# A change to a kernel

A Trainium2 kernel in raw Bass. Each change is traced through the code before it is run; then its result is given, and at the end why.

## The inputs

From the reference program:

~~~python
kernel_name = 'mk_seq_postln_d2_jaxref_r8_32e182'
~~~

The reference program's inputs, by name, type and shape:

~~~text
L0_attn_x: float32 [4, 1024, 128]
L0_attn_qkv_w: float32 [128, 384]
L0_attn_qkv_b: float32 [384]
L0_attn_out_w: float32 [128, 128]
L0_attn_out_b: float32 [128]
L0_attn_g_attn: float32 [128]
L0_attn_b_attn: float32 [128]
L0_attn_g1: float32 [128]
L0_attn_b1: float32 [128]
L0_attn_g2: float32 [128]
L0_attn_b2: float32 [128]
L0_attn_w_ctx: float32 [128, 128]
L0_attn_w_x: float32 [128, 128]
L0_attn_b_inl: float32 [128]
L0_attn_ff_w1: float32 [128, 512]
L0_attn_ff_b1: float32 [512]
L0_attn_ff_w2: float32 [512, 128]
L0_attn_ff_b2: float32 [128]
L0_ffn_weight: float32 [128, 128]
L0_ffn_disha: float32 [64, 128]
L1_attn_Wqkv: float32 [128, 384]
L1_attn_bqkv: float32 [384]
L1_attn_Wout: float32 [128, 128]
L1_attn_bout: float32 [128]
L1_ffn_W1: float32 [128, 512]
L1_ffn_b1: float32 [512]
L1_ffn_W2: float32 [512, 128]
L1_ffn_b2: float32 [128]
~~~

## The kernel

This version passes the check below. Parts that the changes do not touch are left out, as marked.

~~~python
import concourse.bass as bass
from concourse import mybir
from contextlib import ExitStack
F32 = mybir.dt.float32
BF16 = mybir.dt.bfloat16
ALU = mybir.AluOpType
ACT = mybir.ActivationFunctionType
AX_X = mybir.AxisListType.X
P = 128
B, SEQ, D = 4, 1024, 128
H, HD = 16, 8
FF = 512
ITERS = 8
DT = 0.1
EPS = 1e-5
TOK = B * SEQ
TILES = TOK // P
BANK = 512
CH = 512
CT = CH // P
NCH = 4
NLOOP = TOK // (CH * NCH)
# ... lines 23 to 25 left out
PARTS = 3
MROW = NPROD * HD
ROWS = 64
GH = 4
PAIRS = GH // 2
NG = H // GH
QT = SEQ // P
QH = SEQ // CH
NGRP = B * NG
NPER = NGRP * QH
# ... lines 36 to 41 stand in the diff
        if out and part == order[j - 1] + 1:
            out[-1][2] += 1
        else:
            out.append([j, part, 1])
    return out
LOADS = 2 * 16 * (len(part_runs(QPART)) + len(part_runs(KPART)))
W_AT = {}
_at = 0
for _n, _w in (("q0", D), ("k0", D), ("v0", D), ("o0", D), ("ctx", D), ("x", D), ("f1", FF), ("f2", FF),
# ... lines 51 to 58 left out
def chunk_tiles(it, c):
    return bass.ds((it * NCH + c) * CT, CT)
# ... lines 61 to 66 left out
        for n, at in enumerate(range(0, keys, BANK)):
# ... lines 68 to 75 left out
def stage_semaphores(nc, ctx, prefix, taken):
    def sem(n):
        taken.append(ctx.enter_context(nc.semaphore(f"{prefix}_{n}")))
        return taken[-1]
    return sem
def retire(nc, taken):
    with nc.Block() as block:
        @block.sync
        def _(sp):
            for s in taken:
                sp.sem_clear(s)
def load_group(sp, scr, slots, loaded, g):
    b, u = divmod(g, NG)
    for side, order in enumerate((QPART, KPART)):
        for j, part, n in part_runs(order):
            heads = scr[side][part * HD:(part + n) * HD, u * GH:(u + 1) * GH, b * SEQ:(b + 1) * SEQ]\
                .rearrange("d (h two) t -> two d h t", two=2)
            for par in range(2):
                sp.dma_start(slots[side][u][ROWS * par + j * HD:ROWS * par + (j + n) * HD, :, :], heads[par])\
                    .then_inc(loaded[u], 16)
def attention_order(NU, m_ends, k_ends, step_last):
# ... lines 97 to 100 left out
    at = {}
# ... lines 102 to 107 left out
    for m, last in enumerate(step_last):
        first = last if m == 0 or step_last[m - 1] == last - 1 else last - 1
        if first == last:
            put(last + 2, ("weigh", m, 0, 1))
        else:
            put(last + 2, ("weigh", m, 0, 2))
            put(last + 3, ("weigh", m, 1, 2))
    for q in range(NPER):
        put(m_ends[q] - ahead, ("split", q))
        put(m_ends[q] - 1 - ahead + 4, ("turn_max", q))
        put(k_ends[q] + 3, ("evacuate", q))
        put(k_ends[q] + 4, ("turn_out", q))
# ... lines 120 to 126 stand in the diff
    assert len(kunits) == NU
    u_ends = [max(k for k, x in enumerate(units) if x[0] == qh) + 1 for qh in range(QH)]
    s_ends = [max(k for k, x in enumerate(kunits) if steps[x[0]][0] == qh) + 1 for qh in range(QH)]
    m_ends = [g * NU + e for g in range(NGRP) for e in u_ends]
    k_ends = [g * NU + e for g in range(NGRP) for e in s_ends]
    step_end = [max(k for k, x in enumerate(kunits) if x[0] == n) for n in range(NS)]
    step_last = [g * NU + e for g in range(NGRP) for e in step_end]
    first_of = [min(n for n, s in enumerate(steps) if s[0] == qh) for qh in range(QH)]
    last_of = [max(n for n, s in enumerate(steps) if s[0] == qh) for qh in range(QH)]
    diagonal = [causal and kt * P >= qh * CH for qh, kt, _ in steps]
    ND = sum(diagonal)
    PRING = 4
    RING = 3
    MCOLS = GH * CT
    order = attention_order(NU, m_ends, k_ends, step_last)
    ring = [e for e in order if e[0] in ("key", "max", "turn_max", "turn_out")]
# ... lines 143 to 146 left out
    with ExitStack() as ctx:
        def sb(n, shape, dt):
            return ctx.enter_context(nc.sbuf_tensor(f"{name}_{n}", shape, dt))
        sem = stage_semaphores(nc, ctx, name, taken)
# ... lines 151 to 155 left out
        rest = sb("rest", [P, MCOLS], F32)
        parts = [sb(f"parts{i}", [P, 3, MCOLS], BF16) for i in range(2)]
# ... lines 158 to 160 left out
        ps = ctx.enter_context(nc.psum_tensor(f"{name}_ps", [P, 8 * BANK], F32))
# ... lines 162 to 165 left out
        max_rows = [sem(f"max_rows{i}") for i in range(4)]
        (scored, reduced, keyed, exped, masked, weighed, evacuated, out_turned, recips, normed, max_split, split_part,
         max_turned, max_copied, max_stored, v_clear, v_ready, cleared, joined) = (sem(n) for n in (
# ... lines 169 to 171 left out
        @block.sync
        def _(sp):
            def put_max(q):
                g, qh = divmod(q, QH)
                sp.wait_ge(max_copied, q + 1)
                sp.dma_start(scr_m[q, :, :], msp[q % 2][:, :]).then_inc(max_stored, 16)
                sp.wait_ge(max_stored, 16 * (q + 1))
                mine = scr_m[q, :, :].rearrange("(s h two t) c -> two s h t c", s=3, two=2, t=CT)
# ... lines 180 to 187 stand in the diff
                    if g:
                        sp.wait_ge(keyed, g * NU + 1)
                    load_group(sp, scr, slots, loaded, g + 3)
                elif entry[0] == "turn_max":
                    put_max(entry[1])
        @block.gpsimd
        def _(pool):
            def values(g):
                b, u = divmod(g, NG)
                if g >= 2:
                    pool.wait_ge(weighed, NS * (g - 1))
                pool.tensor_copy(vs[g % 2][:, :, :, 0:HD],
                                 v_tm[:, b * QT:(b + 1) * QT, u * GH * HD:(u + 1) * GH * HD]
                                 .rearrange("p t (h d) -> p t h d", d=HD)).then_inc(v_ready, 1)
            def split(q):
                flat, to = negm[q % 2].rearrange("p h t -> p (h t)"), parts[q % 2]
# ... lines 204 to 387 left out
    def __init__(self, ctx, nc, taken, name, roots):
        def sb(n, shape):
            return ctx.enter_context(nc.sbuf_tensor(f"{name}_{n}", shape, F32))
        sem = stage_semaphores(nc, ctx, name, taken)
        self.eps, self.neg_half = roots
        self.bst, self.mv = sb("bst", [P, NCH, CT, 6]), sb("mv", [P, NCH, CT, 2])
        self.ve, self.rs = sb("ve", [P, NCH, CT]), sb("rs", [P, NCH, CT])
        self.stats_in, self.mean_var, self.eps_added, self.rooted, self.done = (
            sem(n) for n in ("stats_in", "mean_var", "eps_added", "rooted", "done"))
    def on_vector(self, dve, n0, before, src, dst):
        def stats(c):
            for t in range(CT):
                last = dve.bn_stats(self.bst[:, c, t, :], src(c)[:, t, :])
            last.then_inc(self.stats_in, 1)
# ... lines 402 to 405 left out
        def scale(c):
            dve.wait_ge(self.rooted, n0 + c + 1)
            for t in range(CT):
                last = dve.tensor_scalar(dst(c)[:, t, :], src(c)[:, t, :], self.mv[:, c, t, 0:1],
                                         self.rs[:, c, t:t + 1], ALU.subtract, ALU.mult)
            last.then_inc(self.done, 1)
# ... lines 412 to 424 left out
    def root(self, pool, n, c):
        pool.wait_ge(self.mean_var, n + 1)
        pool.tensor_tensor(self.ve[:, c, :], self.mv[:, c, :, 1], self.eps[:, 0:CT], ALU.add)\
            .then_inc(self.eps_added, 1)
        pool.wait_ge(self.eps_added, n + 1)
        pool.tensor_tensor(self.rs[:, c, :], self.ve[:, c, :], self.neg_half[:, 0:CT], ALU.pow)\
            .then_inc(self.rooted, 1)
def turn(pe, bank, src, ident):
    for t in range(CT):
        last = pe.transpose(bank[:, t * P:(t + 1) * P], src[:, t * P:(t + 1) * P], ident)
    return last
def tokens_out(pe, bank, src, weight):
    for t in range(CT):
        last = pe.matmul(bank[:, t * P:(t + 1) * P], src[:, t * P:(t + 1) * P], weight, start=True, stop=True)
    return last
class Qkv:
    def __init__(self, ctx, nc, taken, name, wq, wk, wv, bq, bk, bv, scr, slots, loaded, written, v_tm, x32, part):
        sem = stage_semaphores(nc, ctx, name, taken)
        self.w, self.wv = (wq, wk), wv
        self.b, self.bv, self.scr, self.v_tm, self.x32 = (bq, bk), bv, scr, v_tm, x32
        self.part, self.slots, self.loaded, self.written = part, slots, loaded, written
        self.mm = [sem("q_mm"), sem("k_mm")]
        self.ev = [sem("q_ev"), sem("k_ev")]
        self.first = [sem("q_first"), sem("k_first")]
        self.rest1 = [sem("q_rest1"), sem("k_rest1")]
        self.second = [sem("q_second"), sem("k_second")]
        self.parted = [sem("q_parted"), sem("k_parted")]
        self.v_mm, self.v_ev = sem("v_mm"), sem("v_ev")
# ... lines 453 to 484 left out
    def rest(self, eng, s, it):
        for c in range(NCH):
            eng.wait_ge(self.first[s], NCH * it + c + 1)
            eng.tensor_tensor(self.x32[s][:, c, :], self.x32[s][:, c, :], self.part[s][:, c, 0, :], ALU.subtract)\
                .then_inc(self.rest1[s], 1)
        for c in range(NCH):
            eng.wait_ge(self.second[s], NCH * it + c + 1)
            eng.tensor_tensor(self.part[s][:, c, 2, :], self.x32[s][:, c, :], self.part[s][:, c, 1, :],
                              ALU.subtract).then_inc(self.parted[s], 1)
    def values(self, dve, it, bank):
        for c in range(NCH):
            dve.wait_ge(self.v_mm, NCH * it + c + 1)
            dve.tensor_tensor(self.v_tm[:, chunk_tiles(it, c), :], bank[4 + c].rearrange("p (t f) -> p t f", f=P),
                              self.bv.unsqueeze(1).to_broadcast([P, CT, P]), ALU.add).then_inc(self.v_ev, 1)
# ... lines 499 to 515 left out
def rows(t):
    return t.rearrange("p (t f) -> p t f", f=P)
def banks(ps):
    return [ps[:, n * BANK:(n + 1) * BANK] for n in range(8)]
def first_stage(nc, taken, W, C, R, scr, slots, loaded, written, x_in, x_tm, v_tm, ident, roots):
    with ExitStack() as ctx:
        def sb(n, shape=(P, NCH, CH), dt=F32):
            return ctx.enter_context(nc.sbuf_tensor(f"a_{n}", list(shape), dt))
        sem = stage_semaphores(nc, ctx, "a", taken)
        part = [sb(f"part{i}", (P, NCH, PARTS, CH), BF16) for i in range(2)]
        n_tm, xT, q32, k32 = sb("n_tm"), sb("xT"), sb("q32"), sb("k32")
        bank = banks(ctx.enter_context(nc.psum_tensor("a_ps", [P, 8 * BANK], F32)))
        ln = Norm(ctx, nc, taken, "a_ln", roots)
        qkv = Qkv(ctx, nc, taken, "a_qkv", W("q0"), W("k0"), W("v0"), C("bq0"), C("bk0"), R("bv0"),
# ... lines 530 to 533 left out
        def _(sp):
            qkv.on_sync(sp)
        @block.gpsimd
        def _(pool):
# ... lines 538 to 543 left out
        def _(act):
# ... lines 545 to 553 left out
        def _(dve):
            dve.sem_inc(qkv.v_ev, FREE)
            dve.sem_inc(qkv.parted[0], FREE)
            with dve.Fori(0, NLOOP) as it:
                def before(c):
                    dve.wait_ge(x_in[c * CH // SEQ], 16 * (it + 1))
                ln.on_vector(dve, NCH * it, before, lambda c: x_tm[:, chunk_tiles(it, c), :],
                             lambda c: rows(n_tm[:, c, :]))
                qkv.values(dve, it, bank)
                qkv.rest(dve, 0, it)
        @block.tensor
        def _(pe):
            with pe.Fori(0, NLOOP) as it:
                for c in range(NCH):
                    pe.wait_ge(ln.done, NCH * it + c + 1)
# ... lines 569 to 796 stand in the diff
            return ctx.enter_context(nc.sbuf_tensor(f"e_{n}", list(shape), dt))
        sem = stage_semaphores(nc, ctx, "e", taken)
        xb, x1, y3, yb, hT, x4, y4 = (sb(n) for n in "xb x1 y3 yb hT x4 y4".split())
        at, aT = hh = sb("at_hh0"), sb("aT_hh1")
        bank = banks(ctx.enter_context(nc.psum_tensor("e_ps", [P, 8 * BANK], F32)))
        ln5, ln6 = (Norm(ctx, nc, taken, f"e_ln{i}", roots) for i in (5, 6))
        (at_ready, at_turned, aT_ready, o_mm, xb_ready, x1_ready, yb_ready, y3_turned, hT_ready, f_mm, relued, d_mm,
         x4_ready) = (sem(n) for n in ("at_ready at_turned aT_ready o_mm xb_ready x1_ready yb_ready y3_turned "
                                       "hT_ready f_mm relued d_mm x4_ready").split())
        stored = [sem(f"stored{c}") for c in range(NCH)]
        block = ctx.enter_context(nc.Block())
        @block.sync
        def _(sp):
            for c in range(NCH):
                sp.sem_inc(stored[c], FREE)
# ... lines 812 to 819 left out
        def _(pool):
# ... lines 821 to 859 left out
            def norm(ln, n0, before, src, dst):
                ln.on_vector(dve, n0, before, lambda c: rows(src[:, c, :]), lambda c: rows(dst[:, c, :]))
# ... lines 862 to 879 left out
        def _(pe):
            pe.sem_inc(d_mm, FREE)
            with pe.Fori(0, NLOOP) as it:
# ... lines 883 to 894 left out
                def down(c):
                    pe.wait_ge(relued, FREE + 4 * (n0 + c) + 4)
                    for i in range(CT):
                        for j in range(4):
                            last = pe.matmul(bank[c][:, i * P:(i + 1) * P], hh[c % 2][:, j, i * P:(i + 1) * P],
                                             W("g2")[:, j * P:(j + 1) * P], start=j == 0, stop=j == 3)
                    last.then_inc(d_mm, 1)
# ... lines 902 to 912 left out
def two_layer_kernel(nc, x, w_pack, c_pack, r_pack, out):
    scr = [nc.dram_tensor(f"scr_{n}", [PARTS * HD, H, TOK], BF16, kind="Internal").ap() for n in ("q0", "k0", "q1", "k1")]
    scr_m = [nc.dram_tensor(f"scr_m{i}", [NPER, 3 * GH * CT, P], BF16, kind="Internal").ap() for i in range(2)]
    with ExitStack() as ctx:
        def sb(n, shape, dt=F32):
            return ctx.enter_context(nc.sbuf_tensor(n, shape, dt))
        def sem(n):
            return ctx.enter_context(nc.semaphore(n))
        def words(t):
            return t.rearrange("p h t -> p (h t)").bitcast(F32)
        x_tm = sb("x_tm", [P, TILES, D])
        v_tm = sb("v_tm", [P, TILES, D])
        attn_tm = sb("attn_tm", [P, TILES, D])
        w_sb = sb("w_sb", [P, W_COLS])
# ... lines 927 to 939 stand in the diff
        def C(n):
# ... lines 941 to 948 stand in the diff
        W_FIRST = 3 * D
        with nc.Block() as block:
            @block.sync
            def _(sp):
                for b in range(B):
                    if b >= len(x_in):
                        sp.wait_ge(x_in[b % len(x_in)], 16 * (b // len(x_in)))
                    sp.dma_start(x_tm[:, b * QT:(b + 1) * QT, :],
                                 x[b, :, :].rearrange("(n p) d -> p n d", p=P)).then_inc(x_in[b % len(x_in)], 16)
                sp.dma_start(w_sb[:, W_FIRST:], w_pack[:, W_FIRST:]).then_inc(w_in, 16)
                sp.wait_ge(cut_out, 2)
                sp.wait_ge(id_ready, 1)
                for par in range(2):
                    for j in range(2):
                        for to, of in ((mask2, mask_neg), (id2, ident_bf)):
                            sp.dma_start(to[ROWS * par:ROWS * (par + 1), j, :], of[ROWS * j:ROWS * (j + 1), :])\
                                .then_inc(halved, 16)
                sp.wait_ge(halved, 8 * 16)
            @block.scalar
            def _(act):
# ... lines 969 to 975 left out
            def _(pool):
                pool.memset(ident[:, :], 0.0).then_inc(blank, 1)
                pool.memset(mask_neg[:, :], 0.0).then_inc(blank, 1)
                pool.memset(roots[0][:, :], EPS)
                pool.memset(roots[1][:, :], -0.5)
                pool.wait_ge(blank, 2)
                pool.affine_select(out=ident[:, :], in_=ident[:, :], compare_op=ALU.not_equal, fill=1.0, base=0,
                                   pattern=[[-1, P]], channel_multiplier=1).then_inc(cut_out, 1)
                pool.affine_select(out=mask_neg[:, :], in_=mask_neg[:, :], compare_op=ALU.is_ge, fill=-3.0e38, base=0,
                                   pattern=[[-1, P]], channel_multiplier=1).then_inc(cut_out, 1)
            @block.vector
            def _(dve):
                for u in range(NG):
                    dve.memset(words(slots[1][u][:, :, :]), BF16_ONES)
                dve.wait_ge(cut_out, 1)
# ... lines 991 to 1008 stand in the diff
    import numpy as np
    import concourse.bacc as bacc
    from concourse import mybir as mb
    from concourse.bass_utils import run_bass_kernel_spmd
    a = {n: np.asarray(v) for n, v in inputs.items()}
    def by_dim(w):
        return w.reshape(w.shape[:-1] + (H, HD)).swapaxes(-1, -2).reshape(w.shape)
    def parts0(w):
# ... lines 1017 to 1030 left out
    bq1, bk1, bv1 = parts1(a["L1_attn_bqkv"])
# ... lines 1032 to 1038 left out
    for name, v in (("x", a["L0_attn_x"]), ("w_pack", w_pack), ("c_pack", c_pack), ("r_pack", r_pack)):
        v = np.ascontiguousarray(v)
        arrays[f"in_{name}"] = v
        args.append(nc.dram_tensor(f"in_{name}", v.shape, mb.dt.from_np(v.dtype), kind="ExternalInput").ap())
    args.append(nc.dram_tensor("out_0", (B, SEQ, D), mb.dt.float32, kind="ExternalOutput").ap())
# ... lines 1044 to 1046 left out
~~~

## The check

Each version is built for the chip and then run in the instruction-level simulator with its race detector on. The run must end, and the outputs must be finite and agree with the reference within bounds. A version can fail by a data race, a semaphore race, a deadlock, NaN or inf, wrong values, a read of memory that it has not written, or a refusal by the build. The simulator fills memory that was never written with NaN and refuses most reads of bytes that still belong to an earlier tile.

## Change 1, to the kernel above

~~~diff
--- before.py
+++ after.py
@@ -36,6 +36,7 @@
 SCALE = 1.0 / float(HD) ** 0.5
 BF16_ONES = 1.0 + 0x3F80 / 2 ** 23
 FREE = 1
+LAG = 5
 def part_runs(order):
     out = []
     for j, part in enumerate(order):
@@ -120,7 +121,7 @@
     kinds = ("split", "key", "max", "weigh", "evacuate", "turn_max", "turn_out")
     out = [e for t in sorted(at) for e in sorted(at[t], key=lambda e: (kinds.index(e[0]), e[1:]))]
     return out
-def attention(nc, taken, name, causal, scr, scr_m, slots, loaded, written, v_tm, attn_tm, ident, mask2, id2, ident_bf):
+def attention(nc, taken, name, causal, scr, scr_m, slots, loaded, written, written_all, v_tm, attn_tm, ident, mask2, id2, ident_bf):
     steps, units = key_steps(causal), max_units(causal)
     kunits = key_units(steps)
     NS, NU = len(steps), len(units)
@@ -180,8 +181,8 @@
                 for par in range(2):
                     dst = Qs[g % NG][ROWS * par + MROW:ROWS * par + MROW + 3, :, qh * CH:(qh + 1) * CH]
                     sp.dma_start(dst.rearrange("p h (t c) -> p h t c", c=P), mine[par]).then_inc(max_rows[q % 4], 16)
-            for c in range(NCH):
-                sp.wait_ge(written[c], 2 * 16 * NLOOP + FREE)
+            for s in written:
+                sp.wait_ge(s, written_all)
             for entry in order:
                 if entry[0] == "key" and entry[1] % NU == 0 and entry[1] // NU + 3 < NGRP:
                     g = entry[1] // NU
@@ -569,228 +570,291 @@
                     pe.wait_ge(qkv.ev[1], FREE + NCH * it)
                     turn(pe, bank[c], n_tm[:, c, :], ident).then_inc(n_turned, 1)
                 qkv.pe(pe, it, x_ready, xT, bank)
-def middle_stage(nc, taken, W, C, R, scr, slots, loaded, written, x_tm, v_tm, attn_tm, ident, roots,
-                 wx_step, w_lin):
+def wave(steps, lag):
+    order = [(i + lag * b, b, name) for i, name in enumerate(steps) for b in range(B)]
+    return [(name, b) for _, b, name in sorted(order)]
+class RowNorm:
+    def __init__(self, ctx, nc, taken, name, roots):
+        def sb(n, shape):
+            return ctx.enter_context(nc.sbuf_tensor(f"{name}_{n}", shape, F32))
+        sem = stage_semaphores(nc, ctx, name, taken)
+        self.eps, self.neg_half = roots
+        self.bst, self.mv = sb("bst", [P, B, QT, 6]), sb("mv", [P, B, QT, 2])
+        self.ve, self.rs = sb("ve", [P, B, QT]), sb("rs", [P, B, QT])
+        self.stats_in, self.mean_var, self.eps_added, self.rooted, self.done = (
+            sem(n) for n in ("stats_in", "mean_var", "eps_added", "rooted", "done"))
+    def stats(self, dve, b, src):
+        for t in range(QT):
+            last = dve.bn_stats(self.bst[:, b, t, :], src[:, t * P:(t + 1) * P])
+        last.then_inc(self.stats_in, 1)
+        dve.wait_ge(self.stats_in, b + 1)
+        for t in range(QT):
+            last = dve.bn_aggr(self.mv[:, b, t, :], self.bst[:, b, t, :])
+        last.then_inc(self.mean_var, 1)
+    def root(self, pool, b):
+        pool.wait_ge(self.mean_var, b + 1)
+        pool.tensor_tensor(self.ve[:, b, :], self.mv[:, b, :, 1], self.eps[:, 0:QT], ALU.add).then_inc(self.eps_added, 1)
+        pool.wait_ge(self.eps_added, b + 1)
+        pool.tensor_tensor(self.rs[:, b, :], self.ve[:, b, :], self.neg_half[:, 0:QT], ALU.pow).then_inc(self.rooted, 1)
+    def scale(self, dve, b, src, dst):
+        dve.wait_ge(self.rooted, b + 1)
+        for t in range(QT):
+            last = dve.tensor_scalar(dst[:, t * P:(t + 1) * P], src[:, t * P:(t + 1) * P], self.mv[:, b, t, 0:1],
+                                     self.rs[:, b, t:t + 1], ALU.subtract, ALU.mult)
+        last.then_inc(self.done, 1)
+def turn_batch(pe, bank, src, ident):
+    for t in range(QT):
+        last = pe.transpose(bank[:, t * P:(t + 1) * P], src[:, t * P:(t + 1) * P], ident)
+    return last
+def batch_mm(pe, bank, weight, src, start=True):
+    for i in range(QH):
+        last = pe.matmul(bank[:, i * CH:(i + 1) * CH], weight, src[:, i * CH:(i + 1) * CH], start=start, stop=True,
+                         skip_group_check=not start)
+    return last
+def batch_tokens_out(pe, bank, src, weight):
+    for t in range(QT):
+        last = pe.matmul(bank[:, t * P:(t + 1) * P], src[:, t * P:(t + 1) * P], weight, start=True, stop=True)
+    return last
+BETA = (1.0 - DT) ** 0.5
+def middle_stage(nc, taken, W, C, R, scr, slots, loaded, written, x_tm, v_tm, attn_tm, ident, roots, wx_of, w_lin):
+    steps = (["turn_attn", "out", "turn_out", "scale1", "turn1", "ctx"] + [("scan", k) for k in range(ITERS)]
+             + ["turn_xs", "scale2", "turn2"] + [("up", j) for j in range(4)] + [("down", i) for i in range(4)]
+             + ["scale3", "turn3", "lin", "scale4", "turn4", "q", "k", "v"])
+    order = wave(steps, LAG)
+    up_b = 1.0 - DT * DT
     with ExitStack() as ctx:
-        def sb(n, shape=(P, NCH, CH), dt=F32):
+        def sb(n, shape, dt=F32):
             return ctx.enter_context(nc.sbuf_tensor(f"m_{n}", list(shape), dt))
         sem = stage_semaphores(nc, ctx, "m", taken)
-        pool3 = ctx.enter_context(nc.sbuf_tensor("m_n_x2_xx", [P, 3, NCH, CH], F32))
-        n_tm = pool3[:, 0, :, :]
-        x2 = y2p = pool3[:, 1, :, :]
-        xx = pool3[:, 2, :, :]
-        parts = pool3[:, :, :, :].rearrange("p a c t -> p (a c t)").bitcast(BF16)
-        parts = parts.rearrange("p (s c j t) -> p s c j t", s=2, c=NCH, j=PARTS)
-        part = [parts[:, s, :, :, :] for s in range(2)]
-        both = ctx.enter_context(nc.sbuf_tensor("m_u_t", [P, 2, NCH, CH], F32))
-        at = u = both[:, 0, :, :]
-        aT = t = both[:, 1, :, :]
-        hh = [both[:, i, :, :] for i in range(2)]
-        cT = hT = sb("cT_hT")
-        x1 = x3 = sb("x1_x3")
-        xs = y1 = sb("xs_y1")
-        w = y2 = sb("w_y2")
-        bank = banks(ctx.enter_context(nc.psum_tensor("m_ps", [P, 8 * BANK], F32)))
-        ln1, ln2, ln3, ln4 = (Norm(ctx, nc, taken, f"m_ln{i}", roots) for i in range(1, 5))
-        qkv = Qkv(ctx, nc, taken, "m_qkv", W("q1"), W("k1"), W("v1"), C("bq1"), C("bk1"), R("bv1"),
-                  scr, slots, loaded, written, v_tm, (hh[0], hh[1]), part)
-        (at_ready, at_turned, aT_ready, c_mm, cT_ready, c_turned, x1_ready, n1_turned, xs_ready, z_ready,
-         tanhed, lagged, sped, moved, xs_turned, xb_ready, x2_ready, xx_ready, n2_turned, hT_ready, f_mm, gelued,
-         o_mm, x3_ready, y1_turned, y1T_ready, lin_mm, y2p_ready, y2_turned, y2T_ready, y2_kept) = (sem(n) for n in (
-             "at_ready at_turned aT_ready c_mm cT_ready c_turned x1_ready n1_turned xs_ready z_ready tanhed lagged "
-             "sped moved xs_turned xb_ready x2_ready xx_ready n2_turned hT_ready f_mm gelued o_mm x3_ready y1_turned "
-             "y1T_ready lin_mm y2p_ready y2_turned y2T_ready y2_kept").split())
+        three = sb("three", (P, B, 3, SEQ))
+        flat = lambda t, b: t[:, b * QT:(b + 1) * QT, :].rearrange("p t f -> p (t f)")
+        aT = n_tm = u = [three[:, b, 0, :] for b in range(B)]
+        ring = [[three[:, b, 1 + i, :] for i in range(2)] for b in range(B)]
+        y1 = [three[:, b, 1, :] for b in range(B)]
+        tT = sb("cT_hT", (P, B, SEQ))
+        cT = cx = hT = yT = [tT[:, b, :] for b in range(B)]
+        attn = x1 = x3 = r1q = [flat(attn_tm, b) for b in range(B)]
+        xx = r1k = [flat(v_tm, b) for b in range(B)]
+        xs_tm = [flat(x_tm, b) for b in range(B)]
+        parts = three[:, :, :, :].rearrange("p b a t -> p b (a t)").bitcast(BF16)
+        parts = parts.rearrange("p b (s j t) -> p b s j t", s=2, j=PARTS)
+        hh = [[ring[b][0], ring[b][1], x1[b], n_tm[b]] for b in range(B)]
+        ps = ctx.enter_context(nc.psum_tensor("m_ps", [P, 8 * BANK], F32))
+        bank = [ps[:, 2 * b * BANK:2 * (b + 1) * BANK] for b in range(B)]
+        ln1, ln2, ln3, ln4 = (RowNorm(ctx, nc, taken, f"m_ln{i}", roots) for i in range(1, 5))
+        (at_turned, aT_ready, c_mm, cT_ready, c_turned, x1_ready, n1_turned, xs_ready, ctx_mm, cx_ready, xs_turned,
+         x2_ready, xb_ready, xx_ready, n2_turned, hT_ready, o_mm, x3_ready, y1_turned, y1T_ready, lin_mm, y2_turned,
+         y2T_ready, v_mm, v_ready) = (sem(n) for n in (
+             "at_turned aT_ready c_mm cT_ready c_turned x1_ready n1_turned xs_ready ctx_mm cx_ready xs_turned "
+             "x2_ready xb_ready xx_ready n2_turned hT_ready o_mm x3_ready y1_turned y1T_ready lin_mm y2_turned "
+             "y2T_ready v_mm v_ready").split())
+        z_ready, tanhed, refilled, moved, lagged, f_mm, gelued = (
+            [sem(f"{n}{b}") for b in range(B)] for n in "z_ready tanhed refilled moved lagged f_mm gelued".split())
+        s_mm, s_first, s_rest, s_second, s_parted = (
+            [sem(f"{s}_{n}") for s in "qk"] for n in "mm first rest second parted".split())
         block = ctx.enter_context(nc.Block())
         @block.sync
         def _(sp):
-            qkv.on_sync(sp)
+            for name, b in order:
+                if name == "v":
+                    for s in range(2):
+                        sp.wait_ge(s_parted[s], b + 1)
+                        dst = scr[s][:, :, b * SEQ:(b + 1) * SEQ]
+                        sp.dma_start(dst.rearrange("(j d) h t -> (d h) j t", d=HD), parts[:, b, s, :, :])\
+                            .then_inc(written[b], 16)
+                    if b == 0:
+                        sp.wait_ge(written[0], 32)
+                        for g in range(NG - 1):
+                            load_group(sp, scr, slots, loaded, g)
         @block.gpsimd
         def _(pool):
-            pool.sem_inc(qkv.parted[1], FREE)
-            with pool.Fori(0, NLOOP) as it:
-                n0 = NCH * it
-                for c in range(NCH):
-                    ln1.root(pool, n0 + c, c)
-                for c in range(NCH):
-                    for i in range(NCH):
-                        if c == 0:
-                            pool.wait_ge(written[i], FREE + 2 * 16 * it)
-                    pool.tensor_tensor(rows(xx[:, c, :]), x_tm[:, chunk_tiles(it, c), :],
-                                       R("fb2").unsqueeze(1).to_broadcast([P, CT, P]), ALU.add)\
-                        .then_inc(xb_ready, 1)
-                for k in range(ITERS):
-                    for c in range(NCH):
-                        m = (ITERS * it + k) * NCH + c
-                        pool.wait_ge(tanhed, m + 1)
-                        if k:
-                            pool.wait_ge(moved, m - NCH + 1)
-                        pool.tensor_tensor((t if k else w)[:, c, :], u[:, c, :], xs[:, c, :], ALU.subtract)\
-                            .then_inc(lagged, 1)
-                for c in range(NCH):
-                    pool.wait_ge(x2_ready, n0 + c + 1)
-                    pool.wait_ge(xb_ready, n0 + c + 1)
-                    pool.tensor_tensor(xx[:, c, :], xx[:, c, :], x2[:, c, :], ALU.add).then_inc(xx_ready, 1)
-                for c in range(NCH):
-                    ln2.root(pool, n0 + c, c)
-                for c in range(NCH):
-                    ln3.root(pool, n0 + c, c)
-                for c in range(NCH):
-                    ln4.root(pool, n0 + c, c)
-                qkv.rest(pool, 1, it)
+            for name, b in order:
+                if name == "turn_attn":
+                    pool.tensor_tensor(rows(xx[b]), rows(xs_tm[b]), R("fb2").unsqueeze(1).to_broadcast([P, QT, P]),
+                                       ALU.add).then_inc(xb_ready, 1)
+                elif name == "turn_out":
+                    ln1.root(pool, b)
+                elif name == "turn_xs":
+                    ln2.root(pool, b)
+                    pool.wait_ge(x2_ready, b + 1)
+                    pool.wait_ge(xb_ready, b + 1)
+                    pool.tensor_tensor(xx[b], xx[b], x1[b], ALU.add).then_inc(xx_ready, 1)
+                elif name == ("down", 3):
+                    ln3.root(pool, b)
+                elif name == "lin":
+                    ln4.root(pool, b)
         @block.scalar
         def _(act):
-            act.sem_inc(qkv.ev[0], FREE)
-            act.sem_inc(qkv.ev[1], FREE)
-            with act.Fori(0, NLOOP) as it:
-                n0 = NCH * it
-                for c in range(NCH):
-                    act.wait_ge(qkv.parted[0], FREE + n0)
-                    act.activation(rows(at[:, c, :]), attn_tm[:, chunk_tiles(it, c), :], ACT.Copy)\
-                        .then_inc(at_ready, 1)
-                for c in range(NCH):
-                    act.wait_ge(at_turned, n0 + c + 1)
-                    act.wait_ge(qkv.parted[1], FREE + n0)
-                    act.activation(aT[:, c, :], bank[c], ACT.Copy).then_inc(aT_ready, 1)
-                for c in range(NCH):
-                    act.wait_ge(c_mm, n0 + c + 1)
-                    act.activation(cT[:, c, :], bank[4 + c], ACT.Identity, bias=C("bo0")).then_inc(cT_ready, 1)
-                for c in range(NCH):
-                    act.wait_ge(n1_turned, n0 + c + 1)
-                    act.activation(xs[:, c, :], bank[4 + c], ACT.Identity, bias=C("b1"), scale=C("g1"))\
-                        .then_inc(xs_ready, 1)
-                for k in range(ITERS):
-                    for c in range(NCH):
-                        m = (ITERS * it + k) * NCH + c
-                        act.wait_ge(z_ready, m + 1)
-                        act.activation(u[:, c, :], bank[c], ACT.Tanh, bias=C("b_inl")).then_inc(tanhed, 1)
-                for c in range(NCH):
-                    act.wait_ge(n2_turned, n0 + c + 1)
-                    act.activation(hT[:, c, :], bank[c], ACT.Identity, bias=C("b2"), scale=C("g2"))\
-                        .then_inc(hT_ready, 1)
-                for c in range(NCH):
-                    for j in range(4):
-                        act.wait_ge(f_mm, 4 * (n0 + c) + j + 1)
-                        if c >= 2:
-                            act.wait_ge(o_mm, n0 + c - 1)
-                        act.activation(hh[c % 2][:, j, :], bank[4 + j], ACT.Gelu, bias=C(f"f{j}"))\
-                            .then_inc(gelued, 1)
-                for c in range(NCH):
-                    act.wait_ge(y1_turned, n0 + c + 1)
-                    act.activation(hT[:, c, :], bank[4 + c], ACT.Copy).then_inc(y1T_ready, 1)
-                for c in range(NCH):
-                    act.wait_ge(y2_turned, n0 + c + 1)
-                    act.activation(hT[:, c, :], bank[4 + c], ACT.Copy).then_inc(y2T_ready, 1)
-                    act.activation(x_tm[:, chunk_tiles(it, c), :], rows(y2[:, c, :]), ACT.Copy).then_inc(y2_kept, 1)
-                act.wait_ge(ln4.done, n0 + NCH)
-                qkv.act(act, it, bank)
+            for name, b in order:
+                if name == "turn_attn":
+                    act.wait_ge(at_turned, b + 1)
+                    act.activation(aT[b], bank[b], ACT.Copy).then_inc(aT_ready, 1)
+                elif name == "out":
+                    act.wait_ge(c_mm, b + 1)
+                    act.activation(cT[b], bank[b], ACT.Identity, bias=C("bo0")).then_inc(cT_ready, 1)
+                elif name == "turn1":
+                    act.wait_ge(n1_turned, b + 1)
+                    act.activation(ring[b][0], bank[b], ACT.Identity, bias=C("b1"), scale=C("g1")).then_inc(xs_ready, 1)
+                elif name == "ctx":
+                    act.wait_ge(ctx_mm, b + 1)
+                    act.activation(cx[b], bank[b], ACT.Copy).then_inc(cx_ready, 1)
+                elif name[0] == "scan":
+                    k = name[1]
+                    act.wait_ge(z_ready[b], k + 1)
+                    if k:
+                        act.wait_ge(moved[b], k)
+                    act.activation(u[b], bank[b], ACT.Tanh, bias=C("b_inl")).then_inc(tanhed[b], 1)
+                    if k < ITERS - 1:
+                        act.wait_ge(tanhed[b], k + 1)
+                        act.activation(bank[b], cx[b], ACT.Copy).then_inc(refilled[b], 1)
+                elif name == "turn2":
+                    act.wait_ge(n2_turned, b + 1)
+                    act.activation(hT[b], bank[b], ACT.Identity, bias=C("b2"), scale=C("g2")).then_inc(hT_ready, 1)
+                elif name[0] == "up":
+                    j = name[1]
+                    act.wait_ge(f_mm[b], j + 1)
+                    if j == 2:
+                        act.wait_ge(xx_ready, b + 1)
+                    act.activation(hh[b][j], bank[b], ACT.Gelu, bias=C(f"f{j}")).then_inc(gelued[b], 1)
+                elif name == "turn3":
+                    act.wait_ge(y1_turned, b + 1)
+                    act.activation(yT[b], bank[b], ACT.Copy).then_inc(y1T_ready, 1)
+                elif name == "turn4":
+                    act.wait_ge(y2_turned, b + 1)
+                    act.activation(yT[b], bank[b], ACT.Copy).then_inc(y2T_ready, 1)
+                elif name in ("q", "k"):
+                    s = "qk".index(name)
+                    act.wait_ge(s_mm[s], b + 1)
+                    act.activation(parts[:, b, s, 0, :], bank[b], ACT.Identity, bias=C(f"b{name}1")).then_inc(s_first[s], 1)
+                    act.wait_ge(s_rest[s], b + 1)
+                    act.activation(parts[:, b, s, 1, :], (r1q, r1k)[s][b], ACT.Copy).then_inc(s_second[s], 1)
         @block.vector
         def _(dve):
-            def norm(ln, n0, before, src, dst):
-                ln.on_vector(dve, n0, before, lambda c: rows(src[:, c, :]), lambda c: rows(dst[:, c, :]))
-            dve.sem_inc(qkv.v_ev, FREE)
-            dve.sem_inc(qkv.parted[0], FREE)
-            with dve.Fori(0, NLOOP) as it:
-                n0 = NCH * it
-                def before_ln1(c):
-                    dve.wait_ge(c_turned, n0 + c + 1)
-                    dve.tensor_tensor(rows(x1[:, c, :]), rows(bank[c]), x_tm[:, chunk_tiles(it, c), :], ALU.add)\
-                        .then_inc(x1_ready, 1)
-                    dve.wait_ge(x1_ready, n0 + c + 1)
-                for c in range(NCH):
-                    dve.wait_ge(written[c], FREE + 2 * 16 * it)
-                norm(ln1, n0, before_ln1, x1, n_tm)
-                for k in range(ITERS):
-                    for c in range(NCH):
-                        m = (ITERS * it + k) * NCH + c
-                        dve.wait_ge(lagged, m + 1)
-                        if k:
-                            dve.scalar_tensor_tensor(out=w[:, c, :], in0=w[:, c, :], scalar=1.0 - DT, in1=t[:, c, :],
-                                                     op0=ALU.mult, op1=ALU.add).then_inc(sped, 1)
-                            dve.wait_ge(sped, ((ITERS - 1) * it + k - 1) * NCH + c + 1)
-                        dve.scalar_tensor_tensor(out=xs[:, c, :], in0=w[:, c, :], scalar=DT * DT, in1=xs[:, c, :],
-                                                 op0=ALU.mult, op1=ALU.add).then_inc(moved, 1)
-                def before_ln2(c):
-                    dve.wait_ge(xs_turned, n0 + c + 1)
-                    dve.tensor_tensor(x2[:, c, :], bank[4 + c], x1[:, c, :], ALU.add).then_inc(x2_ready, 1)
-                    dve.wait_ge(x2_ready, n0 + c + 1)
-                norm(ln2, n0, before_ln2, x2, n_tm)
-                def before_ln3(c):
-                    dve.wait_ge(o_mm, n0 + c + 1)
-                    dve.wait_ge(xx_ready, n0 + c + 1)
-                    dve.tensor_tensor(x3[:, c, :], bank[c], xx[:, c, :], ALU.add).then_inc(x3_ready, 1)
-                    dve.wait_ge(x3_ready, n0 + c + 1)
-                norm(ln3, n0, before_ln3, x3, y1)
-                def before_ln4(c):
-                    dve.wait_ge(lin_mm, n0 + c + 1)
-                    dve.tensor_tensor(y2p[:, c, :], bank[c], y1[:, c, :], ALU.add).then_inc(y2p_ready, 1)
-                    dve.wait_ge(y2p_ready, n0 + c + 1)
-                norm(ln4, n0, before_ln4, y2p, y2)
-                qkv.values(dve, it, bank)
-                qkv.rest(dve, 0, it)
+            for name, b in order:
+                if name == "turn_out":
+                    dve.wait_ge(c_turned, b + 1)
+                    dve.tensor_tensor(x1[b], bank[b], xs_tm[b], ALU.add).then_inc(x1_ready, 1)
+                    dve.wait_ge(x1_ready, b + 1)
+                    ln1.stats(dve, b, x1[b])
+                elif name == "scale1":
+                    ln1.scale(dve, b, x1[b], n_tm[b])
+                elif name == "ctx":
+                    dve.wait_ge(xs_ready, b + 1)
+                    dve.tensor_scalar(ring[b][1], ring[b][0], up_b / BETA, None, ALU.mult).then_inc(lagged[b], 1)
+                elif name[0] == "scan":
+                    k = name[1]
+                    now, then = ring[b][k % 2], ring[b][(k + 1) % 2]
+                    dve.wait_ge(tanhed[b], k + 1)
+                    dve.wait_ge(lagged[b], k + 1)
+                    dve.scalar_tensor_tensor(out=then, in0=u[b], scalar=DT * DT / BETA ** (k + 1), in1=then,
+                                             op0=ALU.mult, op1=ALU.add).then_inc(moved[b], 1)
+                    if k < ITERS - 1:
+                        dve.wait_ge(moved[b], k + 1)
+                        dve.scalar_tensor_tensor(out=now, in0=then, scalar=(2.0 - DT - DT * DT) / BETA, in1=now,
+                                                 op0=ALU.mult, op1=ALU.subtract).then_inc(lagged[b], 1)
+                elif name == "turn_xs":
+                    dve.wait_ge(xs_turned, b + 1)
+                    dve.scalar_tensor_tensor(out=x1[b], in0=bank[b], scalar=BETA ** ITERS, in1=x1[b],
+                                             op0=ALU.mult, op1=ALU.add).then_inc(x2_ready, 1)
+                    dve.wait_ge(x2_ready, b + 1)
+                    ln2.stats(dve, b, x1[b])
+                elif name == "scale2":
+                    ln2.scale(dve, b, x1[b], n_tm[b])
+                elif name == ("down", 3):
+                    dve.wait_ge(o_mm, b + 1)
+                    dve.wait_ge(xx_ready, b + 1)
+                    dve.tensor_tensor(x3[b], bank[b], xx[b], ALU.add).then_inc(x3_ready, 1)
+                    dve.wait_ge(x3_ready, b + 1)
+                    ln3.stats(dve, b, x3[b])
+                elif name == "scale3":
+                    ln3.scale(dve, b, x3[b], y1[b])
+                elif name == "lin":
+                    dve.wait_ge(lin_mm, b + 1)
+                    ln4.stats(dve, b, bank[b])
+                elif name == "scale4":
+                    dve.wait_ge(xb_ready, b + 1)
+                    ln4.scale(dve, b, bank[b], xs_tm[b])
+                elif name in ("q", "k"):
+                    s = "qk".index(name)
+                    rest = (r1q, r1k)[s][b]
+                    dve.wait_ge(s_first[s], b + 1)
+                    dve.scalar_tensor_tensor(out=rest, in0=bank[b], scalar=C(f"b{name}1"), in1=parts[:, b, s, 0, :],
+                                             op0=ALU.add, op1=ALU.subtract).then_inc(s_rest[s], 1)
+                    if name == "k":
+                        for s in range(2):
+                            dve.wait_ge(s_second[s], b + 1)
+                            dve.tensor_tensor(parts[:, b, s, 2, :], (r1q, r1k)[s][b], parts[:, b, s, 1, :], ALU.subtract)\
+                                .then_inc(s_parted[s], 1)
+                elif name == "v":
+                    dve.wait_ge(v_mm, b + 1)
+                    dve.wait_ge(s_parted[1], b + 1)
+                    dve.tensor_tensor(rows(r1k[b]), rows(bank[b]), R("bv1").unsqueeze(1).to_broadcast([P, QT, P]), ALU.add)\
+                        .then_inc(v_ready, 1)
         @block.tensor
         def _(pe):
-            with pe.Fori(0, NLOOP) as it:
-                n0 = NCH * it
-                for c in range(NCH):
-                    pe.wait_ge(at_ready, n0 + c + 1)
-                    pe.wait_ge(qkv.ev[1], FREE + n0)
-                    turn(pe, bank[c], at[:, c, :], ident).then_inc(at_turned, 1)
-                for c in range(NCH):
-                    pe.wait_ge(aT_ready, n0 + c + 1)
-                    pe.wait_ge(qkv.v_ev, FREE + n0)
-                    pe.matmul(bank[4 + c], W("o0"), aT[:, c, :], start=True, stop=True).then_inc(c_mm, 1)
-                for c in range(NCH):
-                    pe.wait_ge(cT_ready, n0 + c + 1)
-                    turn(pe, bank[c], cT[:, c, :], ident).then_inc(c_turned, 1)
-                for c in range(NCH):
-                    pe.wait_ge(ln1.done, n0 + c + 1)
-                    turn(pe, bank[4 + c], n_tm[:, c, :], ident).then_inc(n1_turned, 1)
-                for c in range(NCH):
-                    pe.wait_ge(xs_ready, n0 + c + 1)
-                    pe.matmul(bank[c], W("ctx"), cT[:, c, :], start=True, stop=False)
-                    pe.matmul(bank[c], W("x"), xs[:, c, :], start=False, stop=True).then_inc(z_ready, 1)
-                for k in range(ITERS - 1):
-                    for c in range(NCH):
-                        if k:
-                            pe.wait_ge(sped, ((ITERS - 1) * it + k - 1) * NCH + c + 1)
-                        else:
-                            pe.wait_ge(lagged, ITERS * n0 + c + 1)
-                        pe.matmul(bank[c], wx_step, w[:, c, :], start=False, stop=True, skip_group_check=True)\
-                            .then_inc(z_ready, 1)
-                for c in range(NCH):
-                    pe.wait_ge(moved, (ITERS * it + ITERS - 1) * NCH + c + 1)
-                    turn(pe, bank[4 + c], xs[:, c, :], ident).then_inc(xs_turned, 1)
-                for c in range(NCH):
-                    pe.wait_ge(ln2.done, n0 + c + 1)
-                    turn(pe, bank[c], n_tm[:, c, :], ident).then_inc(n2_turned, 1)
-                def down(c):
-                    pe.wait_ge(gelued, 4 * (n0 + c) + 4)
-                    for i in range(CT):
+            for name, b in order:
+                if name == "turn_attn":
+                    turn_batch(pe, bank[b], attn[b], ident).then_inc(at_turned, 1)
+                elif name == "out":
+                    pe.wait_ge(aT_ready, b + 1)
+                    batch_mm(pe, bank[b], W("o0"), aT[b]).then_inc(c_mm, 1)
+                elif name == "turn_out":
+                    pe.wait_ge(cT_ready, b + 1)
+                    turn_batch(pe, bank[b], cT[b], ident).then_inc(c_turned, 1)
+                elif name == "turn1":
+                    pe.wait_ge(ln1.done, b + 1)
+                    turn_batch(pe, bank[b], n_tm[b], ident).then_inc(n1_turned, 1)
+                elif name == "ctx":
+                    pe.wait_ge(xs_ready, b + 1)
+                    batch_mm(pe, bank[b], W("ctx"), cT[b]).then_inc(ctx_mm, 1)
+                elif name[0] == "scan":
+                    k = name[1]
+                    if k == 0:
+                        pe.wait_ge(cx_ready, b + 1)
+                    else:
+                        pe.wait_ge(refilled[b], k)
+                        pe.wait_ge(moved[b], k)
+                    batch_mm(pe, bank[b], wx_of[k], ring[b][k % 2], start=False).then_inc(z_ready[b], 1)
+                elif name == "turn_xs":
+                    pe.wait_ge(moved[b], ITERS)
+                    turn_batch(pe, bank[b], ring[b][0], ident).then_inc(xs_turned, 1)
+                elif name == "turn2":
+                    pe.wait_ge(ln2.done, b + 1)
+                    turn_batch(pe, bank[b], n_tm[b], ident).then_inc(n2_turned, 1)
+                elif name[0] == "up":
+                    j = name[1]
+                    if j == 0:
+                        pe.wait_ge(hT_ready, b + 1)
+                    else:
+                        pe.wait_ge(gelued[b], j)
+                    batch_mm(pe, bank[b], W("f1")[:, j * P:(j + 1) * P], hT[b]).then_inc(f_mm[b], 1)
+                elif name[0] == "down":
+                    pe.wait_ge(gelued[b], 4)
+                    for t in (2 * name[1], 2 * name[1] + 1):
                         for j in range(4):
-                            last = pe.matmul(bank[c][:, i * P:(i + 1) * P], hh[c % 2][:, j, i * P:(i + 1) * P],
+                            last = pe.matmul(bank[b][:, t * P:(t + 1) * P], hh[b][j][:, t * P:(t + 1) * P],
                                              W("f2")[:, j * P:(j + 1) * P], start=j == 0, stop=j == 3)
-                    last.then_inc(o_mm, 1)
-                pe.wait_ge(x2_ready, n0 + NCH)
-                for c in range(NCH):
-                    pe.wait_ge(hT_ready, n0 + c + 1)
-                    for j in range(4):
-                        if c:
-                            pe.wait_ge(gelued, 4 * (n0 + c - 1) + j + 1)
-                        pe.matmul(bank[4 + j], W("f1")[:, j * P:(j + 1) * P], hT[:, c, :], start=True, stop=True)\
-                            .then_inc(f_mm, 1)
-                    if c:
-                        down(c - 1)
-                down(NCH - 1)
-                for c in range(NCH):
-                    pe.wait_ge(ln3.done, n0 + c + 1)
-                    turn(pe, bank[4 + c], y1[:, c, :], ident).then_inc(y1_turned, 1)
-                for c in range(NCH):
-                    pe.wait_ge(y1T_ready, n0 + c + 1)
-                    tokens_out(pe, bank[c], hT[:, c, :], w_lin).then_inc(lin_mm, 1)
-                for c in range(NCH):
-                    pe.wait_ge(ln4.done, n0 + c + 1)
-                    turn(pe, bank[4 + c], y2[:, c, :], ident).then_inc(y2_turned, 1)
-                qkv.pe(pe, it, y2T_ready, hT, bank)
+                    if name[1] == 3:
+                        last.then_inc(o_mm, 1)
+                elif name == "turn3":
+                    pe.wait_ge(ln3.done, b + 1)
+                    turn_batch(pe, bank[b], y1[b], ident).then_inc(y1_turned, 1)
+                elif name == "lin":
+                    pe.wait_ge(y1T_ready, b + 1)
+                    batch_tokens_out(pe, bank[b], yT[b], w_lin).then_inc(lin_mm, 1)
+                elif name == "turn4":
+                    pe.wait_ge(ln4.done, b + 1)
+                    turn_batch(pe, bank[b], xs_tm[b], ident).then_inc(y2_turned, 1)
+                elif name in ("q", "k"):
+                    s = "qk".index(name)
+                    if s == 0:
+                        pe.wait_ge(y2T_ready, b + 1)
+                    else:
+                        pe.wait_ge(s_rest[0], b + 1)
+                    batch_mm(pe, bank[b], W(f"{name}1"), yT[b]).then_inc(s_mm[s], 1)
+                elif name == "v":
+                    pe.wait_ge(s_rest[1], b + 1)
+                    batch_tokens_out(pe, bank[b], yT[b], W("v1")).then_inc(v_mm, 1)
 def last_stage(nc, taken, W, C, R, out, x_tm, attn_tm, ident, roots):
     with ExitStack() as ctx:
         def sb(n, shape=(P, NCH, CH), dt=F32):
@@ -927,13 +991,13 @@
         c_sb = sb("c_sb", [P, len(C_AT)])
         r_sb = sb("r_sb", [P, len(R_AT), D])
         slots = [[sb(f"{side}s{u}", [P, PAIRS, SEQ], BF16) for u in range(NG)] for side in "QK"]
-        wx_step = sb("wx_step", [P, D])
+        wx = sb("wx", [P, ITERS - 1, D])
         w_lin = sb("w_lin", [P, D])
         ident = sb("ident", [P, P])
         ident_bf = sb("ident_bf", [P, P], BF16)
         mask_neg = sb("mask_neg", [P, P], BF16)
         mask2, id2 = sb("mask2", [P, 2, P], BF16), sb("id2", [P, 2, P], BF16)
-        roots = [sb("eps", [P, CT]), sb("neg_half", [P, CT])]
+        roots = [sb("eps", [P, QT]), sb("neg_half", [P, QT])]
         def W(n):
             at, width = W_AT[n]
             return w_sb[:, at:at + width]
@@ -941,8 +1005,8 @@
             return c_sb[:, C_AT[n]:C_AT[n] + 1]
         def R(n):
             return r_sb[:, R_AT[n], :]
-        w_first_in, w_in, small_in, blank, cut_out, id_ready, halved = (sem(n) for n in (
-            "w_first_in w_in small_in blank cut_out id_ready halved").split())
+        w_first_in, w_in, small_in, blank, cut_out, id_ready, halved, lin_added = (sem(n) for n in (
+            "w_first_in w_in small_in blank cut_out id_ready halved lin_added").split())
         x_in = [sem(f"x_in{i}") for i in range(B // NLOOP)]
         loaded = [[sem(f"loaded{layer}_{u}") for u in range(NG)] for layer in range(2)]
         written = [[sem(f"written{layer}_{c}") for c in range(NCH)] for layer in range(2)]
@@ -991,18 +1055,21 @@
                 dve.tensor_copy(ident_bf[:, :], ident[:, :]).then_inc(id_ready, 1)
         taken = []
         first_stage(nc, taken, W, C, R, scr[0:2], slots, loaded[0], written[0], x_in, x_tm, v_tm, ident[:, :], roots)
-        attention(nc, taken, "l0", True, scr[0:2], scr_m[0], slots, loaded[0], written[0], v_tm, attn_tm,
+        attention(nc, taken, "l0", True, scr[0:2], scr_m[0], slots, loaded[0], written[0], 2 * 16 * NLOOP + FREE, v_tm, attn_tm,
                   ident[:, :], mask2, id2, ident_bf[:, :])
         retire(nc, taken)
         with nc.Block() as block:
             @block.vector
             def _(dve):
                 dve.wait_ge(w_in, 16)
-                dve.tensor_scalar(wx_step[:, :], W("x"), DT * DT, None, ALU.mult)
-                dve.tensor_tensor(w_lin[:, :], W("lin"), W("dis"), ALU.add)
+                for k in range(1, ITERS):
+                    dve.tensor_scalar(wx[:, k - 1, :], W("x"), BETA ** k, None, ALU.mult)
+                dve.tensor_tensor(w_lin[:, :], W("lin"), W("dis"), ALU.add).then_inc(lin_added, 1)
+                dve.wait_ge(lin_added, 1)
+                dve.tensor_tensor(w_lin[:, :], w_lin[:, :], ident[:, :], ALU.add)
         middle_stage(nc, [], W, C, R, scr[2:4], slots, loaded[1], written[1], x_tm, v_tm, attn_tm, ident[:, :],
-                     roots, wx_step[:, :], w_lin[:, :])
-        attention(nc, [], "l1", False, scr[2:4], scr_m[1], slots, loaded[1], written[1], v_tm, attn_tm,
+                     roots, [W("x")] + [wx[:, k, :] for k in range(ITERS - 1)], w_lin[:, :])
+        attention(nc, [], "l1", False, scr[2:4], scr_m[1], slots, loaded[1], written[1], 2 * 16, v_tm, attn_tm,
                   ident[:, :], mask2, id2, ident_bf[:, :])
         last_stage(nc, [], W, C, R, out, x_tm, attn_tm, ident[:, :], roots)
 def kernel(**inputs):
~~~

### Trace

1. The diff, hunk by hunk.
- `LAG = 5` is new. `attention` takes `written_all`, and its sync engine waits for that value on each semaphore of `written`.
- `middle_stage` is rewritten. The chunk loop is replaced by `wave(steps, LAG)` over four batches. Buffers are `three`, `tT`, and views of `attn_tm`, `v_tm` and `x_tm`. Each batch owns one pair of PSUM banks. `RowNorm`, `turn_batch`, `batch_mm` and `batch_tokens_out` are added.
- `wx_step` becomes `wx` with seven matrices; `eps` and `neg_half` widen from CT=4 to QT=8; `lin_added` is added; `w_lin` gains the identity.
- The `attention` calls pass 2*16*NLOOP+FREE = 65 and 2*16 = 32.

2. Order of work. `wave` sorts `(i + lag*b, b, name)`. With equal first two fields i is equal too, so a string is never compared with a tuple. Each name meets b = 0, 1, 2, 3 in turn, so shared counters with `b + 1` match one engine's in-order increments. `name[0] == "scan"` on a string compares one character and is false.

3. Can the engines deadlock? All walk the same list, so waits on earlier entries are satisfiable. Within one entry: at "q", PE makes `s_mm`, ACT makes `s_first`, DVE makes `s_rest`, then ACT makes `s_second`; no loop back. At "turn_xs", pool waits for `mean_var`, which DVE raises without waiting for pool. At ("down", 3) DVE waits for `xx_ready`, raised at turn_xs. Scan k on PE wants `refilled` and `moved` at k, both from entry k-1. No cycle appears.

4. Scan values. The old code gives x(k+1) = (2-DT-DT²)x(k) - (1-DT)x(k-1) + DT²u(k). With x(k) = BETA^k r(k) and BETA² = 1-DT, the r(k-1) coefficient is exactly 1.
- k=0: `ring[1]` starts as (1-DT²)/BETA·r0 and gains DT²/BETA·u0, giving r1. Then `now` = c·r1 - r0.
- k=1: `then` is ring[0] and gains DT²/BETA²·u1, giving r2.
- k=7: `then` is ring[0], giving r8, which turn_xs transposes and multiplies by `BETA ** ITERS`.
The matrix list is W("x") followed by BETA^1 to BETA^7, so `wx_of[k]` fits r(k).

5. Scan hazards. PE at k reads ring[k%2] after `moved` ≥ k. DVE rewrites that buffer only after `tanhed` ≥ k+1, which follows `z_ready` and that matmul. DVE waits on its own `moved` before the lagged write and on `lagged` before the next move. ACT rewrites `u` after `moved` ≥ k. The refill waits on `tanhed`, and its read of `cx` follows `cx_ready` → PE → `z_ready`.

6. Does start=False add after an ACT write? The PSUM page of the Trainium skill says engine writes leave the bits alone and a matmul adds where they are set. The ctx matmuls with start=True set both banks' bits. k=0 adds to the context product; k≥1 adds to the refill. No other TensorE write enters that pair before turn_xs. `skip_group_check` is true for these calls.

7. PSUM sharing per batch: each write follows the previous reader through `aT_ready`, `cT_ready`, `ln1.done`, `xs_ready`, `cx_ready`, `tanhed` and `refilled`, `moved` 8, `ln2.done`, `hT_ready`, `gelued`, `ln3.done`, `y1T_ready`, `ln4.done`, `y2T_ready`, `s_rest[0]` and `s_rest[1]`. `s_rest` also covers ACT's read, since DVE waited for `s_first`. Different batches use disjoint pairs. Each matmul stays at 512 columns or fewer within one bank. `down` closes each tile's four-step group before opening the next in that bank.

8. Buffer aliases. hh[2] is `x1`: pool's read is closed by ACT's `xx_ready` wait at j=2, and scale2's by `ln2.done`. hh[3] is `n_tm`, closed by `n2_turned`. hh[0] and hh[1] are the ring, last read before `moved` 8 and `xs_turned`. x3 follows `o_mm` and `xx_ready`. y1 overwrites ring[0] after `o_mm`. `x_tm` is rewritten at scale4, after `xb_ready`. The old sum lin + y1 now comes from `w_lin` holding the identity, so y1 may be overwritten by `parts` at k.

9. Q and K parts. One batch of `three` is 12 KiB, or 6144 bf16 = 2·3·1024. `r1q` in attn_tm and `r1k` in v_tm are free by then. DVE waits for each `s_second` before the third part; values for v wait for `s_parted[1]` before overwriting `r1k`. The DRAM view "(j d) h t -> (d h) j t" merges d step 16·TOK with h step TOK, and both sides are [128, 3, 1024]. `written[b]` receives 2·16 = 32, the value both waits use.

10. Operands and space. `scalar_tensor_tensor` has one PSUM tensor input at most, and pool touches no PSUM. The middle stage's large tiles go from 72 KiB to 64 KiB; persistent growth is about 3 KiB, small. Semaphores in the stage go from 65 to 83. Reuse after `taken` is `[]` depends on the builder; under reuse in turn, the stages after `retire` have ample room from the printed names. The `w_lin` in-place add follows `lin_added`; `wx` is complete before the next block, as the old `wx_step` was.

11. What outlives the block? The sync engine issues the last stores, from `parts[:, 3, s]`, and waits only on `written[0]`. The stage's SBUF is then released while batches 1 to 3 may still be read by DMA. Attention's sync engine waits for all of `written`, but its pool runs `values(0)` with no such wait, writing `vs`. Could `vs` lie over `m_three`, bytes 0 to 48 KiB of the stage? The old `pool3` held its parts in the first 24 KiB, so the exposed range has grown. The lines that place `vs`, the early clears, and the old `on_sync` tail are left out. No printed line proves an overlap, and none closes it.

12. Weighing. Arithmetic, counters, banks and aliases all hold on the printed lines. The riskiest new access inside the stage is gelu into `x1` at j=2, closed by `act.wait_ge(xx_ready, b + 1)`. The remaining exposure is the late store from `m_three` against early attention writes, possible but not shown. The forecast is a pass, with a data race as the main alternative.

Verdict before the run: it passes the check (chance of passing: 66 in 100).

### Result

The version failed with a data race.

~~~text
RaceCondition: Single-core race (core 0)
WRITE(l1_vs0) without proper synchronization with prior op READ(m_three) that updates written1_2 to 32, but this WRITE only waited on written1_2 >= 0. The prior op is SDMA packets on HWDGE queue of SP (qSPDynamicHW) engines 0,1,2,3,4,5,6,7,8,9,10,11,12,13,14,15 (#396 on engine 0).
Prior Instruction I-8832 :  SP DMACopy wait:S[m_k_parted]>=3 out=[dt.bfloat16@scr_k1_set+2048:[[4096, 128], [524288, 3], [1, 1024]]] in=[dt.bfloat16@m_three_set+15360:[[24576, 128], [1024, 3], [1, 1024]]] queue=qSPDynamicHW mode=Copy oob_is_err=True cce_op=AluOpType.bypass single_packet=False ant_dge_precooked=True  update:S[written1_2]+=16
Current Instruction I-10928 :  PL Memset out=[dt.float32@l1_vs0_set:[[1024, 128], [1, 1024]]] mode=Const constant=0  update:S[l1_v_clear]++1
~~~

## Trying a fix

Step 11 found it: READ(m_three) is batch 2's K store (offset 15360 = 2·6144 + 3072, after m_k_parted>=3), and WRITE(l1_vs0) is attention's Pool memset. Only `written[0]` is awaited before `middle_stage` frees `three`; the sync engine must await every `written[b]` there.

~~~diff
--- before.py
+++ after.py
@@ -667,4 +667,6 @@
                         for g in range(NG - 1):
                             load_group(sp, scr, slots, loaded, g)
+            for b in range(B):
+                sp.wait_ge(written[b], 32)
         @block.gpsimd
         def _(pool):
~~~

Each `written[b]` gets two stores of 16, so 32 is reached and means both stores have landed. The sync engine then cannot leave the block while `three` is read, and the engines likely meet at the block's end, as the unsemaphored handover of `wx` already needs. No later work feeds these stores, so no deadlock arises. The remaining risk is a second fault in attention or in the values, which the race hid. Chance of passing: 85 in 100.

The patched version stopped with an error in the simulator.

~~~text
RuntimeError: Attempt to update semaphore #252 e_stored1 but uncleared and last updated by m_k_parted
~~~

### A second try, on top of the first

The reported race is gone; the run now reaches a second fault that it hid, so the first cause stands. `e_stored1` got number 252, whose last update came from `m_k_parted`, and nobody cleared it. The printed names count 83 semaphores in the new `middle_stage` (20 in four `RowNorm`s, 25, 28 and 10) against 65 before, and `lin_added` holds one more throughout: 19 more in all. `m_k_parted` is the last of the 83, `e_stored1` the 25th of the last stage's 27. The supply likely runs in turn, so the last stage now comes round to the middle stage's numbers, and step 10's "ample room" is wrong. `middle_stage(nc, [], ...)` throws its list away. Its semaphores must be cleared before reuse: keep the list and call `retire` straight after the stage, before anything later can draw on them.

~~~diff
--- before.py
+++ after.py
@@ -1070,6 +1070,8 @@
                 dve.wait_ge(lin_added, 1)
                 dve.tensor_tensor(w_lin[:, :], w_lin[:, :], ident[:, :], ALU.add)
-        middle_stage(nc, [], W, C, R, scr[2:4], slots, loaded[1], written[1], x_tm, v_tm, attn_tm, ident[:, :],
+        middle_taken = []
+        middle_stage(nc, middle_taken, W, C, R, scr[2:4], slots, loaded[1], written[1], x_tm, v_tm, attn_tm, ident[:, :],
                      roots, [W("x")] + [wx[:, k, :] for k in range(ITERS - 1)], w_lin[:, :])
+        retire(nc, middle_taken)
         attention(nc, [], "l1", False, scr[2:4], scr_m[1], slots, loaded[1], written[1], 2 * 16, v_tm, attn_tm,
                   ident[:, :], mask2, id2, ident_bf[:, :])
~~~

`retire` already clears the first two stages' semaphores this way. The list holds only the middle stage's own ones; `written` and `loaded`, which attention still waits on, are not in it. The overshoot is at most 19 numbers, so the last stage should stay within the 83 cleared. Risks are a different reuse order that reaches the uncleared `l1` semaphores, or wrong values not yet compared. The failed update came in the last stage, so little of the kernel remains untried. Chance of passing: 85 in 100.

The patched version passed the check.

The pass confirms both patches together: the race went with the first, the uncleared semaphore with the second (not run on a chip). Each supplies what was missing, a completion wait and a clear, so the faults are cured. Given up is any overlap of the last stores with attention's start; `retire` adds a block. Pool could wait on `written` in `attention` instead, which would order the reported memset; whether another engine of that stage also writes early over `m_three` stands in left-out lines. That semaphores are handed out in turn rests on unprinted lines. The second try was wrong that little remained untried: the first update of `e_stored1` is the `sp.sem_inc(stored[c], FREE)` that stands at the start of the last stage, so most of that stage had still to run.

## Why change 1 failed

The rule starts from the DMA page of the Trainium skill: of a DMA's own count, only the full one says that all its data has landed; an engine's write over its bytes must be ordered after the DMA has finished with them. The old stores went through `qkv.on_sync`, whose lines are not printed, so what protected them cannot be quoted.

Nothing orders the memset after the store on a chip either. A late DMA could store the memset's zeros into `scr_k1`, giving wrong K values.

The runs showed a second fault. A semaphore given to a new name must first be back at 0, here by a clear, or the new name's counts would start from the old value. Before the change fewer semaphores were drawn, and the lists thrown away for the later stages did no harm in the passing run.

The trace in hindsight. Step 11 found the place and step 12 discounted it: "No printed line proves an overlap, and none closes it" became a forecast of a pass. What was assumed is that the next stage's early Pool writes might miss `m_three`.

The printed code spoke against that. `m_three` takes 48 KiB of the 64 KiB that the stage's two large tiles hold per partition, `ExitStack` frees it, and `attention` allocates its own tensors next. The semaphore list names `v_clear`, an early clear. With three batches' stores (six DMAs) unwaited at the block's end, an open ordering should have outranked a pass. Step 11 named `values(0)` as the early writer; it was the memset that raises `l1_v_clear`.

Step 10 counted 65 and 83 semaphores rightly but concluded "ample room" without counting what the later stages draw; the second run refuted it. The patched version clears the middle stage's semaphores.

Recounts of 72 and 64 KiB and 3 KiB of growth hold.

To carry over. Where a DMA reads a buffer whose bytes an engine will write again, check that the write is ordered after the DMA's full completion count, by a wait before the buffer is released or by one before the write itself. A wait placed on one engine of the next stage does not hold back an engine of that stage whose work is not ordered behind it. When a stage takes more semaphores, check also that those handed out again have been cleared.
